# A change to a kernel

A Trainium2 kernel in raw Bass. Each change is traced through the code before it is run; then its result is given, and at the end why.

## The inputs

From the reference program:

~~~python
kernel_name = 'mk_seq_postln_d1_jaxref_r4_af8b33'
~~~

The reference program's inputs, by name, type and shape:

~~~text
L0_attn_x: float32 [8, 1024, 256]
L0_attn_Wq1: float32 [256, 256]
L0_attn_Wq2: float32 [256, 256]
L0_attn_Wk1: float32 [256, 256]
L0_attn_Wk2: float32 [256, 256]
L0_attn_Wv: float32 [512, 256]
L0_attn_Wc: float32 [256, 512]
L0_attn_gn_w: float32 [32]
L0_attn_gn_b: float32 [32]
L0_attn_gamma: float32 [32]
L0_attn_lq1: float32 [16, 1, 1]
L0_attn_lk1: float32 [16, 1, 1]
L0_attn_lq2: float32 [16, 1, 1]
L0_attn_lk2: float32 [16, 1, 1]
L0_ffn_wqkv: float32 [2, 256, 1536]
L0_ffn_q_scale: float32 [2, 64]
L0_ffn_k_scale: float32 [2, 64]
L0_ffn_wo: float32 [2, 512, 256]
L0_ffn_ln_g: float32 [2, 256]
L0_ffn_ln_b: float32 [2, 256]
L0_ffn_w1: float32 [2, 256, 1364]
L0_ffn_b1: float32 [2, 1364]
L0_ffn_w2: float32 [2, 682, 256]
L0_ffn_b2: float32 [2, 256]
~~~

## The kernel

This version passes the check below. Parts that the changes do not touch are left out, as marked.

~~~python
import math
from contextlib import ExitStack
import concourse.bass as bass
from concourse import mybir
F32 = mybir.dt.float32
BF16 = mybir.dt.bfloat16
ALU = mybir.AluOpType
ACT = mybir.ActivationFunctionType
AX_X = mybir.AxisListType.X
P = 128
EPS = 1e-5
NEG = -3.0e38
START = 64
HEADS = 16
HS = 16
VC = 2 * HS
LAMBDA_INIT = 0.8 - 0.6 * math.exp(-0.3 * (12 - 1))
SCALE = 1.0 / math.sqrt(HS)
Q_PARTS = (0, 0, 0, 1, 1, 2)
K_PARTS = (0, 1, 2, 0, 1, 0)
KDIM = HS * len(Q_PARTS)
KALL = KDIM + 2
UNROLL = 4
# ... lines 24 to 28 left out
HB = 6
HP = -(-HID // HB)
NORM_SHIFT = 10
def done(n):
    return n + START
def sent(n):
    return 16 * n + START
def max_pieces():
    out = []
    for r in range(8):
        for c0 in range(0, (r + 1) * P, 512):
            c1 = min(c0 + 512, (r + 1) * P)
            out.append((r, c0, c1 - c0, c1 == (r + 1) * P))
    return out
def halves(kb):
    out = []
    for half in range(2):
        lo, hi = max(kb * P, half * 512), (half + 1) * 512
        if lo < hi:
            out.append((half, lo, hi))
# ... lines 49 to 54 stand in the diff
        top = [nc.sbuf_base]
        def sb(name, shape, dt):
            n = 2 if dt == BF16 else 4
            for x in shape[1:]:
                n *= x
            at = (top[0] + 31) // 32 * 32
            top[0] = at + n
            return nc.alloc_sbuf_tensor_at(name, shape, dt, offset=at)
        def sem(name):
# ... lines 64 to 67 left out
        ps = ctx.enter_context(nc.psum_tensor("ps", [P, 8, 512], F32))
        psb = ps[:, :, :].bitcast(BF16)
        ones = sb("ones", [P, VC], F32)
# ... lines 71 to 77 left out
        causal = sb("causal", [P, 512], F32)
# ... lines 79 to 83 left out
        lam_in = sb("lam_in", [P, 4, HEADS], F32)
        lam_t = sb("lam_t", [P, 2, HEADS], F32)
        nlam = sb("nlam", [P, HEADS, VC], F32)
# ... lines 87 to 89 left out
        qt = sb("qt", [P, UNROLL, 2, 1024], BF16)
        kt = sb("kt", [P, UNROLL, 2, 1024], BF16)
        va = sb("va", [P, 8, 512], F32)
        vs = sb("vs", [P, 2, 8, 2, VC], F32)
        pt = sb("pt", [P, 2, 2, 1024], F32)
        junk = sb("junk", [P, 2, 512], BF16)
        mc = sb("mc", [P, 2, 2, 8], F32)
        mm = sb("mm", [P, 2, 8], F32)
        nm = sb("nm", [P, 2, 2, 8], BF16)
        mt = sb("mt", [32, P], BF16)
        ev = sb("ev", [P, 1024], F32)
# ... lines 101 to 142 left out
        hh = sb("hh", [HP, 2, HB, 512], F32)
# ... lines 144 to 156 left out
        op_ready = [sem(f"op_ready{u}") for u in range(UNROLL)]
        max_full = sem("max_full")
        max_free = sem("max_free")
        mc_done = sem("mc_done")
        mx_done = sem("mx_done")
# ... lines 162 to 165 left out
        masked = sem("masked")
        vs_ready = sem("vs_ready")
        pv_done = sem("pv_done")
        ev_done = sem("ev_done")
        ln_done = sem("ln_done")
        rb_done = sem("rb_done")
        wy_done = sem("wy_done")
# ... lines 173 to 243 left out
        dve_passed = sem("dve_passed")
        pool_passed = sem("pool_passed")
# ... lines 246 to 249 left out
        def _(sp):
            sp.dma_start(wqk[:], d["wqk"]).then_inc(w_ready, 16)
            sp.dma_start(wv[:], d["wv"]).then_inc(w_ready, 16)
            sp.dma_start(lam_in[:], d["lam"]).then_inc(w_ready, 16)
            sp.dma_start(gnp[:], d["gnp"]).then_inc(w_ready, 16)
            sp.dma_start(identf[:], d["identf"]).then_inc(w_ready, 16)
            sp.dma_start(wc[:], d["wc"]).then_inc(w_ready, 16)
            with sp.Fori(0, nb) as b:
                sp.wait_ge(z_done, done(b * 4))
                sp.dma_start(xt[:], d["x"][bass.ds(b, 1)].rearrange("a c p t -> p (a c) t")).then_inc(x_ready, 16)
                def operands(h):
                    u, c, p0 = h % UNROLL, h // 8, HS * (h % 8)
                    sp.wait_ge(low_done, done(b * 16 + 8 * c + 8))
                    sp.wait_ge(st_full, done((b * 16 + h - 3) * 16))
                    for s in range(6):
                        for t, parts, n in ((qt, Q_PARTS, 0), (kt, K_PARTS, 2)):
# ... lines 266 to 272 stand in the diff
                def values_out(h):
                    sp.wait_ge(wy_done, done(b * 16 + h + 1))
                    if h == 0:
                        sp.wait_ge(norm_done, done(b * 2))
                        sp.wait_ge(stored, sent(b * 2))
# ... lines 278 to 289 stand in the diff
                        values_out(h - 1)
                values_out(HEADS - 1)
                for half in range(2):
                    sp.wait_ge(norm_done, done(b * 2 + half + 1))
                    sp.dma_start(d["sx"][bass.ds(b, 1), :, :, half * 512:half * 512 + 512].rearrange("a c p t -> p (a c) t"),
                                 z[:, :, half * 512:half * 512 + 512]).then_inc(stored, 16)
            sp.wait_ge(stored, sent(nb * 2))
            with sp.Fori(0, LAYERS) as l:
                sp.wait_ge(storedb, sent(l * (nb * 2)))
                for t, name in ((wqkv, "wqkv"), (tabc, "tabc"), (scl, "scl"), (wo, "wo"), (w1, "w1"), (w2, "w2"),
                                (lnp, "lnp"), (b1, "b1"), (b2, "b2")):
                    src = d[name] if name == "tabc" else d[name][bass.ds(l, 1)].rearrange("a p n -> p (a n)")
# ... lines 302 to 304 left out
                    sp.dma_start(t[:], src).then_inc(wl_ready, 16)
                def load(b):
                    lb = l * nb + b
                    sp.wait_ge(xs_ready, done(lb))
                    sp.dma_start(xin[:], d["sx"][bass.ds(lb, 1)].rearrange("a c p t -> p (a c) t")).then_inc(xin_ready, 16)
                def store(b):
                    lb = l * nb + b
                    for half in range(2):
                        sp.wait_ge(xo_done, done(lb * 4 + 2 * half + 2))
                        sp.dma_start(d["sx"][bass.ds(lb + nb, 1), :, :, half * 512:half * 512 + 512].rearrange("a c p t -> p (a c) t"),
                                     xo[:, :, half * 512:half * 512 + 512]).then_inc(storedb, 16)
                load(0)
                with sp.Fori(0, nb - 1) as b:
# ... lines 318 to 320 left out
            sp.wait_ge(storedb, sent(LAYERS * nb * 2))
            with sp.Fori(0, nb) as b:
                sp.wait_ge(storedc, sent(b * 2))
                sp.dma_start(zc[:], d["sx"][bass.ds(b + LAYERS * nb, 1)].rearrange("a c p t -> p (a c) t")).then_inc(z_ready, 16)
                sp.dma_start(xin[:], d["sx"][bass.ds(b, 1)].rearrange("a c p t -> p (a c) t")).then_inc(z_ready, 16)
                for half in range(2):
                    sp.wait_ge(norm_done, done(nb * 2 + b * 2 + half + 1))
                    sp.dma_start(d["out"][bass.ds(b, 1), :, :, half * 512:half * 512 + 512].rearrange("a c p t -> p (a c) t"),
                                 zc[:, :, half * 512:half * 512 + 512]).then_inc(storedc, 16)
            sp.wait_ge(storedc, sent(nb * 2))
        @block.tensor
        def _(pe):
            pe.wait_ge(w_ready, sent(N_W))
            pe.wait_ge(const_ready, done(8))
            pe.wait_ge(ident_ready, done(1))
            def feature_norm(k, src, ready):
                for half in range(2):
                    ready(half)
                    for c in range(2):
                        mmi = pe.matmul(ps[:, 4 + half, :], mean_w[:], src[:, c, half * 512:half * 512 + 512],
                                        start=c == 0, stop=c == 1)
                    mmi.then_inc(mean_full, 1)
                for half in range(2):
                    pe.wait_ge(sq_done, done(k * 2 + half + 1))
                    for c in range(2):
                        mmi = pe.matmul(ps[:, 6 + half, :], mean_w[:], sq[:, c, :], start=c == 0, stop=c == 1)
                    mmi.then_inc(var_full, 1)
            with pe.Fori(0, nb) as b:
                h0 = pe.snap(b * HEADS)
                pe.wait_ge(x_ready, sent(b + 1))
                pe.wait_ge(norm_done, done(b * 2))
                for s in range(QKV_SLOTS):
# ... lines 353 to 358 left out
                            pe.wait_ge(rest_done, done(b * 16 + (o if o < 8 else o - 8) + 1))
                    for kc in range(2):
                        if 8 <= s < 16:
                            blk = s - 8
                            mmi = pe.matmul(ps[:, s % 4, :], xt[:, kc, blk * P:(blk + 1) * P], wv[:, kc, :],
                                            start=kc == 0, stop=kc == 1)
                        else:
                            c, n, half = k // 8, k % 8 // 2, k % 2
# ... lines 367 to 385 stand in the diff
                        pe.wait_ge(mrow_ready, sent(2 * g + 2))
                    pe.wait_ge(exp_done, done(g * 16 + 2 * kb + i - 1))
                    for half, lo, hi in halves(kb):
                        mmi = pe.matmul(ps[:, 2 * i + half, lo - half * 512:hi - half * 512],
# ... lines 390 to 436 stand in the diff
                    for f in range(4):
                        mmi = pe.matmul(ps[:, n, :], wc[:, f, oc * P:(oc + 1) * P], ya[:, f, half * 512:half * 512 + 512],
                                        start=f == 0, stop=f == 3)
                    mmi.then_inc(out_full, 1)
                feature_norm(b, z, lambda half: pe.wait_ge(z_done, done(b * 4 + 2 * half + 2)))
            with pe.Fori(0, LAYERS) as l:
                pe.wait_ge(k2_ready, done(4))
                pe.wait_ge(wl_ready, sent((l + 1) * N_L))
                pe.sem_inc(pe_passed, 1)
                with pe.Fori(0, nb) as b:
                    lb = pe.snap(l * nb + b)
                    def project(par, n):
                        for kc in range(2):
                            mmi = pe.matmul(ps[:, n, :], xw[:, par, kc, :], wqkv[:, kc, n * 512:n * 512 + 512],
                                            start=kc == 0, stop=kc == 1)
                        return mmi
# ... lines 453 to 457 left out
                    def values(W, par):
                        pe.wait_ge(vt_done, done(W))
                        project(par, 2).then_inc(v_full, 1)
                    def transpose_qk(W, par):
                        pe.wait_ge(rot_done, done(W + 1))
                        for hp in range(4):
                            mmi = pe.transpose(ps[:, 3, hp * P:(hp + 1) * P],
                                               rr[:, 0, 2 * hp:2 * hp + 2, :].rearrange("p h e -> p (h e)"), identf[:])
                        mmi.then_inc(tq_full, 1)
                        pe.wait_ge(t_read, done(W * 5))
                        for hp in range(4):
                            mmi = pe.transpose(ps[:, 6, hp * P:(hp + 1) * P],
                                               rr[:, 1, 2 * hp:2 * hp + 2, :].rearrange("p h e -> p (h e)"), identf[:])
                        mmi.then_inc(t_full, 1)
                    def scores(W, par, hp, first):
                        if hp == 0:
                            pe.wait_ge(tq_read, done(W + 1))
                            pe.wait_ge(t_read, done(W * 5 + 1))
                        pe.wait_ge(s_read, done(W * 4 + hp - 1))
                        n = P if first else 256
                        for q in range(2):
                            mmi = pe.matmul(ps[:, 4 + hp % 2, q * 256:q * 256 + n], qp[:, q, hp, :],
                                            kp[:, hp, :, :].rearrange("p a k -> p (a k)")[:, 0:n], start=True, stop=True)
                        mmi.then_inc(s_full, 1)
                    def transpose_p(W, par, hp, first):
                        pe.wait_ge(p_ready, done(W * 4 + hp + 1))
                        pe.wait_ge(t_read, done(W * 5 + hp + 1))
                        for q in range(2):
                            for a in range(1 if first else 2):
                                mmi = pe.transpose(ps[:, 6, (2 * q + a) * P:(2 * q + a + 1) * P],
                                                   sm[:, hp % 2, q, a * P:(a + 1) * P], identf[:])
                        mmi.then_inc(t_full, 1)
                    def weigh(W, par, hp, first):
# ... lines 491 to 494 left out
                        for a in range(1 if first else 2):
                            for q in range(2):
                                mmi = pe.matmul(ps[64 * q:64 * q + 64, 7, hp * P:(hp + 1) * P],
# ... lines 498 to 529 left out
                    for n, (oc, half) in enumerate([(0, 0), (1, 0), (0, 1), (1, 1)]):
# ... lines 531 to 533 left out
                        for f in range(4):
                            mmi = pe.matmul(ps[:, n, :], wo[:, f, oc * P:(oc + 1) * P], ot[:, f, half * 512:half * 512 + 512],
                                            start=f == 0, stop=f == 3)
                        mmi.then_inc(wo_full, 1)
                    for half in range(2):
                        pe.wait_ge(xm_done, done(lb * 4 + 2 * half + 2))
                        for kc in range(2):
                            mmi = pe.matmul(ps[:, 4 + half, :], mean_w[:],
# ... lines 542 to 544 left out
                    for half in range(2):
                        pe.wait_ge(fs_done, done(lb * 2 + half + 1))
                        for kc in range(2):
                            mmi = pe.matmul(ps[:, 6 + half, :], mean_w[:], sqf[:, kc, :], start=kc == 0, stop=kc == 1)
                        mmi.then_inc(fv_full, 1)
                    for half in range(2):
                        pe.wait_ge(hn_done, done(lb * 4 + 2 * half + 2))
                        for j in range(HB):
                            k = half * HB + j
                            for a, (full, free) in enumerate(((a_full, hh_done), (g_full, ge_done))):
                                if k >= 2:
                                    pe.wait_ge(free, done(lb * 12 + k - 1))
                                for kc in range(2):
                                    mmi = pe.matmul(ps[0:HP, 2 * a + k % 2, :], w1[:, kc, a, j, :],
                                                    cn[:, kc, half * 512:half * 512 + 512], start=kc == 0, stop=kc == 1)
                                mmi.then_inc(full, 1)
                    for half in range(2):
                        pe.wait_ge(hh_done, done(lb * 12 + (half + 1) * HB))
                        for oc in range(2):
                            for j in range(HB):
                                mmi = pe.matmul(ps[:, 4 + 2 * half + oc, :], w2[:, j, oc * P:(oc + 1) * P], hh[:, half, j, :],
# ... lines 566 to 571 left out
        def _(act):
            act.wait_ge(w_ready, sent(N_W))
            act.wait_ge(const_ready, done(8))
            act.wait_ge(lam_ready, done(1))
            act.activation(lam_t[:, :, :], lam_t[:, :, :], ACT.Exp, scale=-1.0).then_inc(lam_ready, 1)
            def feature_norm(k, src):
                for half in range(2):
# ... lines 579 to 585 left out
                    act.activation(rl[:, :], rl[:, :], ACT.Exp, scale=-0.5).then_inc(rs_done, 1)
            act.preload_act_table_set("natural_log_exp_and_others")
            with act.Fori(0, nb) as b:
                h0 = act.snap(b * HEADS)
                def middle(k):
                    act.wait_ge(rest_done, done(b * 16 + k + 1))
                    c, n, half = k // 8, k % 8 // 2, k % 2
                    act.activation(part[:, 1, n, c, half * 512:half * 512 + 512], rest[:, k % 2, :],
                                   ACT.Copy).then_inc(mid_done, 1)
                for s in range(QKV_SLOTS):
                    act.wait_ge(proj_full, done(b * QKV_SLOTS + s + 1))
                    if 8 <= s < 16:
                        if s == 8:
                            middle(7)
                        act.activation(va[:, s - 8, :], ps[:, s % 4, :], ACT.Copy).then_inc(v_done, 1)
                    else:
                        k = s if s < 8 else s - 8
                        c, n, half = k // 8, k % 8 // 2, k % 2
                        act.activation(part[:, 0, n, c, half * 512:half * 512 + 512], ps[:, s % 4, :],
                                       ACT.Copy).then_inc(high_done, 1)
                        if k % 8:
                            middle(k - 1)
                middle(15)
                def exps(g, kb):
                    for i in range(2):
                        act.wait_ge(st_full, done(g * 16 + 2 * kb + i + 1))
                        if i == 0:
                            act.wait_ge(pv_done, done(g * 8 + kb - 1))
# ... lines 614 to 625 stand in the diff
                def group(g0, first, last):
                    for u in range(UNROLL):
# ... lines 628 to 643 stand in the diff
                act.wait_ge(gl_done, done(b + 1))
                act.activation(gl[:, :], gl[:, :], ACT.Exp, scale=-0.5).then_inc(gr_done, 1)
                feature_norm(b, z)
            act.preload_act_table_set("natural_log_exp_and_others")
            with act.Fori(0, LAYERS) as l:
                act.wait_ge(wl_ready, sent((l + 1) * N_L))
                act.wait_ge(k2_ready, done(4))
                with act.Fori(0, nb) as b:
                    lb = act.snap(l * nb + b)
# ... lines 653 to 655 left out
                    def inverse_norms(W):
                        act.wait_ge(ssc_done, done(W + 1))
                        act.activation(rn[:, :], rn[:, :], ACT.Ln, scale=float(2 ** (2 * NORM_SHIFT))).then_inc(lnq_done, 1)
                        act.wait_ge(lnq_done, done(W + 1))
                        act.activation(rn2[:, :], rn[:, :], ACT.Exp, scale=-0.5).then_inc(rn_done, 1)
                    def values(W, par):
                        act.wait_ge(v_full, done(W + 1))
                        act.wait_ge(o_full, done(W * 4))
                        act.activation(vt[:, par, :], ps[:, 2, :], ACT.Copy).then_inc(vt_done, 1)
                    def place_qk(W, par):
                        act.wait_ge(tq_full, done(W + 1))
                        for q in range(2):
                            rows = slice(64 * q, 64 * q + 64)
                            i = act.activation(qp[rows, q, :, :], ps[rows, 3, :].rearrange("p (a k) -> p a k", a=4), ACT.Copy)
                        i.then_inc(tq_read, 1)
                        act.wait_ge(t_full, done(W * 5 + 1))
                        act.activation(kp[:, :, par, :], ps[:, 6, :].rearrange("p (a k) -> p a k", a=4), ACT.Copy).then_inc(t_read, 1)
                    def exps(W, hp, first):
                        act.wait_ge(s_read, done(W * 4 + hp + 1))
                        n = P if first else 256
                        for q in range(2):
                            i = act.activation(sm[:, hp % 2, q, 0:n], sm[:, hp % 2, q, 0:n], ACT.Exp, scale=-1.0,
                                               bias=mxw[:, hp, q:q + 1], accum_out=sumw[:, hp, q:q + 1])
                        i.then_inc(e_done, 1)
                    def place_p(W, hp, first):
# ... lines 681 to 683 left out
                        act.activation(ptw[:, hp % 2, :, :].rearrange("p (q a) k -> p q a k", q=2)[:, :, 0:n, :],
                                       ps[:, 6, :].rearrange("p (q a k) -> p q a k", q=2, a=2)[:, :, 0:n, :],
                                       ACT.Copy).then_inc(t_read, 1)
                    def attend(W, par, first=False, last=False):
                        if not last:
# ... lines 689 to 713 left out
                    for half in range(2):
# ... lines 715 to 725 left out
                        for kc in range(2):
                            act.activation(cn[:, kc, half * 512:half * 512 + 512], cn[:, kc, half * 512:half * 512 + 512],
                                           ACT.Identity, scale=lnp[:, 0, kc:kc + 1], bias=lnp[:, 1, kc:kc + 1]).then_inc(hn_done, 1)
# ... lines 729 to 735 left out
        def _(dve):
            dve.memset(mc[:, :, :, :], NEG).then_inc(const_ready, 1)
            dve.memset(kt[96:128, :, :, :], -1.0).then_inc(const_ready, 1)
            dve.wait_ge(w_ready, sent(N_W))
            dve.tensor_copy(ident_b[:], identf[:]).then_inc(ident_ready, 1)
            dve.tensor_tensor(lam_t[:, :, :], lam_in[:, 0:2, :], lam_in[:, 2:4, :], ALU.mult).then_inc(lam_ready, 1)
            dve.wait_ge(lam_ready, done(2))
            dve.tensor_scalar(lam_t[:, :, :], lam_t[:, :, :], 1.0, None, ALU.add).then_inc(lam_ready, 1)
# ... lines 744 to 748 left out
            dve.tensor_scalar(nlam[:, :, :], lam_t[:, 0, :].unsqueeze(2).broadcast_to([P, HEADS, VC]),
                              -LAMBDA_INIT, None, ALU.add).then_inc(lam_ready, 1)
            dve.tensor_tensor(gsc[:, :], gnp[:, 0:2], gnp[:, 2:3].broadcast_to([P, 2]), ALU.mult).then_inc(lam_ready, 1)
            dve.wait_ge(lam_ready, done(7))
            dve.tensor_scalar(gsc[:, :], gsc[:, :], 1.0 - LAMBDA_INIT, None, ALU.mult).then_inc(lam_ready, 1)
            dve.wait_ge(lam_ready, done(8))
            dve.wait_ge(const_ready, done(8))
            def feature_norm(k, src):
                for half in range(2):
                    zh = src[:, :, half * 512:half * 512 + 512]
                    dve.wait_ge(mean_full, done(k * 2 + half + 1))
                    dve.tensor_tensor(zh, zh, ps[:, 4 + half, :].unsqueeze(1).broadcast_to([P, 2, 512]),
                                      ALU.subtract).then_inc(cen_done, 1)
                for half in range(2):
                    zh = src[:, :, half * 512:half * 512 + 512]
                    dve.wait_ge(rs_done, done(k * 2 + half + 1))
                    dve.tensor_tensor(zh, zh, rl[:, :].unsqueeze(1).broadcast_to([P, 2, 512]),
                                      ALU.mult).then_inc(norm_done, 1)
            with dve.Fori(0, nb) as b:
                h0 = dve.snap(b * HEADS)
                for k in range(16):
                    s = k if k < 8 else k + 8
                    c, n, half = k // 8, k % 8 // 2, k % 2
                    dve.wait_ge(high_done, done(b * 16 + k + 1))
# ... lines 773 to 821 stand in the diff
                for j in range(4):
                    dve.tensor_tensor(ya[:, j, :], ya[:, j, :], yb[:, j, :], ALU.add).then_inc(ysum_done, 1)
                    dve.wait_ge(ysum_done, done(b * 4 + j + 1))
                    for half in range(2):
                        dve.bn_stats(bs[:, j, half, :], ya[:, j, half * 512:half * 512 + 512]).then_inc(bn_done, 1)
                    dve.wait_ge(bn_done, done(b * 8 + 2 * j + 2))
                    dve.sem_inc(dve_passed, 1)
                    dve.bn_aggr(mv[:, j, :], bs[:, j, :, :].rearrange("p a s -> p (a s)")).then_inc(bnag_done, 1)
                dve.wait_ge(gr_done, done(b + 1))
                dve.tensor_scalar(ga[:, :], gl[:, :], gsc[:, 0:1], None, ALU.mult).then_inc(ga_done, 1)
                dve.wait_ge(ga_done, done(b + 1))
                dve.tensor_tensor(gb[:, :], mv[:, :, 0], ga[:, :], ALU.mult).then_inc(gt_done, 1)
                dve.wait_ge(gt_done, done(b + 1))
                dve.tensor_scalar(gb[:, :], gb[:, :], -1.0, gsc[:, 1:2], ALU.mult, ALU.add).then_inc(gb_done, 1)
                dve.wait_ge(gb_done, done(b + 1))
                for j in range(4):
                    dve.tensor_scalar(ya[:, j, :], ya[:, j, :], ga[:, j:j + 1], gb[:, j:j + 1],
                                      ALU.mult, ALU.add).then_inc(yn_done, 1)
                for n, (oc, half) in enumerate([(0, 0), (1, 0), (0, 1), (1, 1)]):
                    dve.wait_ge(out_full, done(b * 4 + n + 1))
                    dve.tensor_tensor(z[:, oc, half * 512:half * 512 + 512], ps[:, n, :],
                                      xt[:, oc, half * 512:half * 512 + 512], ALU.add).then_inc(z_done, 1)
                feature_norm(b, z)
            with dve.Fori(0, LAYERS) as l:
                dve.wait_ge(wl_ready, sent((l + 1) * N_L))
                dve.wait_ge(k2_ready, done(4))
                dve.tensor_tensor(tab[:, :, :, :].rearrange("p w a e -> p w (a e)"), tabc[:, :, :, :].rearrange("p w a e -> p w (a e)"),
                                  scl[:, :, :].rearrange("p a e -> p (a e)").unsqueeze(1).broadcast_to([P, WIN, 4 * LD]),
                                  ALU.mult).then_inc(tab_done, 1)
                dve.wait_ge(tab_done, done(l + 1))
                dve.sem_inc(dve_passed, 1)
                with dve.Fori(0, nb) as b:
                    lb = dve.snap(l * nb + b)
                    W0 = dve.snap(lb * WIN)
                    dve.wait_ge(xin_ready, sent(lb + 1))
                    dve.tensor_copy(xs[:, :, 1:1025], xin[:, :, :]).then_inc(xs_ready, 1)
                    def norms(W):
                        dve.wait_ge(sqw_done, done(W + 1))
                        dve.reduce_sum(rn[:, :], sqw[:, :].rearrange("p (h e) -> p h e", e=LD), AX_X).then_inc(ssq_done, 1)
                        dve.wait_ge(ssq_done, done(W + 1))
                        dve.tensor_scalar(rn[:, :], rn[:, :], 1e-24, None, ALU.max).then_inc(ssc_done, 1)
                    def rotate(w, W, k):
                        src = ps[:, 0:2, :].rearrange("p a (h e) -> p a h e", e=LD)
                        t = tab[:, bass.ds(w, 1), :, :].rearrange("p w (a s) e -> p (w a) s e", s=2)
# ... lines 866 to 870 left out
                        else:
# ... lines 872 to 874 left out
                            lo, frm = (0, 32) if k == 1 else (32, 0)
# ... lines 876 to 888 left out
                    def normalise(W, hp, first):
                        dve.wait_ge(e_done, done(W * 4 + hp + 1))
                        dve.reciprocal(sumw[:, hp, :], sumw[:, hp, :]).then_inc(rc_done, 1)
                        dve.wait_ge(rc_done, done(W * 4 + hp + 1))
                        n = P if first else 256
                        for q in range(2):
                            i = dve.tensor_scalar(sm[:, hp % 2, q, 0:n], sm[:, hp % 2, q, 0:n], sumw[:, hp, q:q + 1], None, ALU.mult)
                        i.then_inc(p_ready, 1)
# ... lines 897 to 926 left out
                    for n, (oc, half) in enumerate([(0, 0), (1, 0), (0, 1), (1, 1)]):
                        dve.wait_ge(wo_full, done(lb * 4 + n + 1))
                        xh = xs[:, oc, 1 + half * 512:1 + half * 512 + 512]
                        dve.tensor_tensor(xh, ps[:, n, :], xh, ALU.add).then_inc(xm_done, 1)
# ... lines 931 to 937 left out
                    for half in range(2):
                        ch = cn[:, :, half * 512:half * 512 + 512]
                        dve.wait_ge(fr_done, done(lb * 2 + half + 1))
                        dve.tensor_tensor(ch, ch, rlf[:, :].unsqueeze(1).broadcast_to([P, 2, 512]), ALU.mult).then_inc(fn_done, 1)
                    for k in range(2 * HB):
                        dve.wait_ge(a_full, done(lb * 12 + k + 1))
                        dve.wait_ge(ge_done, done(lb * 12 + k + 1))
                        dve.scalar_tensor_tensor(hh[:, k // HB, k % HB, :], ps[0:HP, k % 2, :], b1[:, 0, k % HB:k % HB + 1],
                                                 ge[:, k % 2, :], ALU.add, ALU.mult).then_inc(hh_done, 1)
                    dve.wait_ge(storedb, sent(lb * 2))
                    for half in range(2):
                        for oc in range(2):
                            dve.wait_ge(w2_full, done(lb * 4 + half * 2 + oc + 1))
                            dve.scalar_tensor_tensor(xo[:, oc, half * 512:half * 512 + 512], ps[:, 4 + 2 * half + oc, :],
                                                     b2[:, oc:oc + 1], xs[:, oc, 1 + half * 512:1 + half * 512 + 512],
                                                     ALU.add, ALU.add).then_inc(xo_done, 1)
                    dve.wait_ge(xo_done, done(lb * 4 + 4))
            with dve.Fori(0, nb) as b:
                dve.wait_ge(z_ready, sent(b * 2 + 2))
                dve.tensor_tensor(zc[:], zc[:], xin[:], ALU.add).then_inc(zsum_done, 1)
                feature_norm(b + nb, zc)
        @block.gpsimd
        def _(pool):
            for s in counters:
                pool.sem_inc(s, START)
            pool.memset(ones[:], 1.0).then_inc(const_ready, 1)
            pool.memset(mean_w[:], 1.0 / 256).then_inc(const_ready, 1)
            pool.memset(eps_c[:], EPS).then_inc(const_ready, 1)
            pool.memset(causal[:], 0.0).then_inc(const_ready, 1)
            pool.memset(junk[:], 0.0).then_inc(const_ready, 1)
            pool.wait_ge(const_ready, done(7))
            pool.affine_select(out=causal[:], in_=causal[:], compare_op=ALU.is_ge, fill=NEG, base=512 - P,
                               pattern=[[-1, 512]], channel_multiplier=1).then_inc(const_ready, 1)
            pool.wait_ge(lam_ready, done(8))
            with pool.Fori(0, nb) as b:
                h0 = pool.snap(b * HEADS)
                for k in range(16):
                    c, n, half = k // 8, k % 8 // 2, k % 2
# ... lines 976 to 989 stand in the diff
                        for kb in range(8):
                            pool.wait_ge(exp_done, done(g * 16 + 2 * kb + 2))
                            pool.sem_inc(pool_passed, 1)
# ... lines 993 to 1000 stand in the diff
            pool.wait_ge(stored, sent(nb * 2))
            pool.memset(window[:], 0.0).then_inc(k2_ready, 1)
            pool.memset(qp[:], 0.0).then_inc(k2_ready, 1)
            pool.memset(xs[:, :, 0:1], 0.0).then_inc(k2_ready, 1)
            pool.wait_ge(k2_ready, done(3))
            for par in range(2):
                own, prev = window[:, par, par * P:(par + 1) * P], window[:, par, (1 - par) * P:(2 - par) * P]
                pool.affine_select(out=own, in_=own, compare_op=ALU.is_ge, fill=NEG, base=0,
                                   pattern=[[-1, P]], channel_multiplier=1)
                i = pool.affine_select(out=prev, in_=prev, compare_op=ALU.is_ge, fill=NEG, base=0,
                                       pattern=[[1, P]], channel_multiplier=-1)
            i.then_inc(k2_ready, 1)
            with pool.Fori(0, LAYERS) as l:
                with pool.Fori(0, nb) as b:
                    W0 = pool.snap((l * nb + b) * WIN)
                    def combine(W):
                        pool.wait_ge(ra_done, done(W * 3 + 3))
                        flat = lambda t: t[:, :, :, :].rearrange("p a h e -> p (a h e)")
                        pool.tensor_tensor(flat(rr), flat(ra), flat(rr), ALU.add).then_inc(rsum_done, 1)
# ... lines 1020 to 1022 left out
                        pool.tensor_tensor(r3, r3, rn2[:, :].unsqueeze(2).broadcast_to([P, 2 * LHEADS, LD]),
                                           ALU.mult).then_inc(rot_done, 1)
                    def tokens(w, W, par):
                        pool.wait_ge(v_full, done(W - 1))
                        pool.sem_inc(pool_passed, 1)
                        for kc in range(2):
                            i = pool.tensor_copy(xw[:, par, kc, :], xs[:, kc, bass.ds(w * P + (1 - kc), P)])
# ... lines 1030 to 1033 left out
                    with pool.Fori(0, WIN // 2 - 1) as j:
                        w = pool.snap(j * 2)
                        W = pool.snap(W0 + w)
# ... lines 1037 to 1044 left out
    half = np.arange(0, LD, 2, dtype=f)
# ... lines 1046 to 1058 left out
def layouts(inp):
# ... lines 1060 to 1086 left out
    qs, ks = f["ffn_q_scale"], f["ffn_k_scale"]
# ... lines 1088 to 1110 left out
~~~

## The check

Each version is built for the chip and then run in the instruction-level simulator with its race detector on. The run must end, and the outputs must be finite and agree with the reference within bounds. A version can fail by a data race, a semaphore race, a deadlock, NaN or inf, wrong values, a read of memory that it has not written, or a refusal by the build. The simulator fills memory that was never written with NaN and refuses most reads of bytes that still belong to an earlier tile.

## Change 1, to the kernel above

~~~diff
--- before.py
+++ after.py
@@ -49,6 +49,13 @@
     return out
 PIECES = max_pieces()
 SLOTS = 2 * len(PIECES) + 1
+BESIDE = (4, 4, 3, 3, 3, 2, 2, 3)
+T_AT = 6
+AHEAD = 2 * SLOTS - 1
+def slot_of(k):
+    return k + (k >= T_AT)
+def bank_of(slot):
+    return 6 + slot % 2
 QKV_SLOTS = 24
 def program(nc, d, nb):
     with ExitStack() as ctx:
@@ -266,7 +273,8 @@
                             sp.dma_start(t[HS * s:HS * (s + 1), u, :, :],
                                          part[p0:p0 + HS, parts[s], n:n + 2, c, :]).then_inc(op_ready[u], 16)
                 def max_rows(h):
-                    sp.wait_ge(max_free, done((b * 16 + h + 1) * SLOTS))
+                    slot = SLOTS - 1 if h == 0 else AHEAD + (h - 1) * SLOTS + (T_AT if h < HEADS - 1 else 0)
+                    sp.wait_ge(max_free, done(b * HEADS * SLOTS + slot + 1))
                     for a in range(2):
                         sp.dma_start(qt[KDIM + a:KDIM + a + 1, h % UNROLL, :, :].rearrange("p i (k q) -> p (i k) q", q=P),
                                      mt[16 * a:16 * a + 16, :]).then_inc(mrow_ready, 16)
@@ -278,12 +286,12 @@
                     for a, t in ((0, ya), (1, yb)):
                         sp.dma_start(t[VC * (h % 4):VC * (h % 4 + 1), h // 4, :],
                                      wy[32 * a:32 * a + 32, h % 2, :]).then_inc(y_ready[h % 2], 16)
-                operands(0)
-                operands(1)
+                for h in range(3):
+                    operands(h)
                 max_rows(0)
                 for h in range(HEADS):
-                    if h + 2 < HEADS:
-                        operands(h + 2)
+                    if h + 3 < HEADS:
+                        operands(h + 3)
                     if h + 1 < HEADS:
                         max_rows(h + 1)
                     if h:
@@ -367,19 +375,18 @@
                             mmi = pe.matmul(ps[:, s % 4, :], wqk[:, kc, n, c, :], xt[:, kc, half * 512:half * 512 + 512],
                                             start=kc == 0, stop=kc == 1)
                     mmi.then_inc(proj_full, 1)
-                def maxima(g, slot0, u, ks):
-                    for k in ks:
-                        r, c0, w, _ = PIECES[k % 12]
-                        i = k // 12
-                        if k == 0:
-                            pe.wait_ge(op_ready[u], sent((g - u) * 3 + 12))
-                        pe.wait_ge(max_free, done(slot0 + k - 1))
-                        pe.matmul(ps[:, 6 + (u + k) % 2, 0:w], qt[0:KDIM, u, i, r * P:(r + 1) * P],
-                                  kt[0:KDIM, u, i, c0:c0 + w], start=True, stop=True).then_inc(max_full, 1)
-                def max_transpose(g, slot0, u):
+                def piece(g, u, k, slot, parity):
+                    r, c0, w, _ = PIECES[k % 12]
+                    i = k // 12
+                    if k == 0:
+                        pe.wait_ge(op_ready[u], sent((g - u) * 3 + 12))
+                    pe.wait_ge(max_free, done(slot - 1))
+                    pe.matmul(ps[:, bank_of(parity), 0:w], qt[0:KDIM, u, i, r * P:(r + 1) * P],
+                              kt[0:KDIM, u, i, c0:c0 + w], start=True, stop=True).then_inc(max_full, 1)
+                def max_transpose(g, slot, parity):
                     pe.wait_ge(nm_done, done(g + 1))
-                    pe.wait_ge(max_free, done(slot0 + 24 - 1))
-                    pe.transpose(psb[0:32, 6 + u % 2, 0:P], nm[:, :, :, :].rearrange("p a i k -> p (a i k)"),
+                    pe.wait_ge(max_free, done(slot - 1))
+                    pe.transpose(psb[0:32, bank_of(parity), 0:P], nm[:, :, :, :].rearrange("p a i k -> p (a i k)"),
                                  ident_b[:]).then_inc(max_full, 1)
                 def scores(g, u, kb, i):
                     if kb == 0 and i == 0:
@@ -390,47 +397,56 @@
                                         kt[0:KALL, u, i, kb * P:(kb + 1) * P], qt[0:KALL, u, i, lo:hi],
                                         start=True, stop=True)
                     mmi.then_inc(st_full, 1)
-                def values(g, u, kb):
+                def values(g, u, kb, n):
+                    half, lo, hi = halves(kb)[n]
                     if kb == 0:
-                        pe.wait_ge(ev_done, done(g))
-                        pe.wait_ge(vs_ready, done(g + 1))
-                    pe.wait_ge(masked, done(g * 8 + kb + 1))
-                    for half, lo, hi in halves(kb):
-                        for q in range(4):
-                            i = q % 2
-                            w = vs[:, u % 2, kb, i, :] if q < 2 else ones[:]
-                            mmi = pe.matmul(ps[32 * q:32 * q + 32, 4 + half, lo - half * 512:hi - half * 512], w,
-                                            pt[:, kb % 2, i, lo:hi], start=kb == 0, stop=kb == 4 * half + 3)
-                    mmi.then_inc(pv_done, 1)
+                        pe.wait_ge(ev_done, done(g * 2 + (half - 1)))
+                    if n == 0:
+                        if kb == 0:
+                            pe.wait_ge(vs_ready, done(g + 1))
+                        pe.wait_ge(masked, done(g * 8 + kb + 1))
+                    for q in range(4):
+                        i = q % 2
+                        w = vs[:, u % 2, kb, i, :] if q < 2 else ones[:]
+                        mmi = pe.matmul(ps[32 * q:32 * q + 32, 4 + half, lo - half * 512:hi - half * 512], w,
+                                        pt[:, kb % 2, i, lo:hi], start=kb == 0, stop=kb == 4 * half + 3)
+                    if n == len(halves(kb)) - 1:
+                        mmi.then_inc(pv_done, 1)
                 def group(g0, slots, last):
                     for u in range(UNROLL):
-                        g, more = g0 + u, not (last and u == UNROLL - 1)
-                        nxt, un, sn = g + 1, (u + 1) % UNROLL, slots + (u + 1) * SLOTS
+                        g = g0 + u
+                        nxt, un = g + 1, (u + 1) % UNROLL
+                        one = not (last and u == UNROLL - 1)
+                        two = not (last and u >= UNROLL - 2)
+                        slot, parity, k = slots + u * SLOTS, 1 + u, 0
                         for kb in range(8):
-                            if more and kb < 4:
-                                maxima(nxt, sn, un, range(6 * kb, 6 * kb + 3))
-                            if more and kb == 5:
-                                max_transpose(nxt, sn, un)
+                            steps = [(values, (g, u, kb, n)) for n in range(len(halves(kb)))]
                             if kb < 7:
-                                scores(g, u, kb + 1, 0)
-                            elif more:
-                                scores(nxt, un, 0, 0)
-                            if more and kb < 4:
-                                maxima(nxt, sn, un, range(6 * kb + 3, 6 * kb + 6))
-                            if kb < 7:
-                                scores(g, u, kb + 1, 1)
-                            elif more:
-                                scores(nxt, un, 0, 1)
-                            values(g, u, kb)
-                maxima(h0, h0 * SLOTS, 0, range(24))
-                max_transpose(h0, h0 * SLOTS, 0)
+                                steps = [(scores, (g, u, kb + 1, 0)), (scores, (g, u, kb + 1, 1))] + steps
+                            elif one:
+                                steps = [(scores, (nxt, un, 0, 0)), (scores, (nxt, un, 0, 1))] + steps
+                            if one and not two and kb == 1:
+                                max_transpose(nxt, slot, parity)
+                            for n, (step, args) in enumerate(steps):
+                                step(*args)
+                                while two and k < sum(BESIDE[:kb]) + BESIDE[kb] * (n + 1) // len(steps):
+                                    if k == T_AT:
+                                        max_transpose(nxt, slot + k, parity + k)
+                                    piece(g + 2, (u + 2) % UNROLL, k, slot + slot_of(k), parity + slot_of(k))
+                                    k += 1
+                first = pe.snap(h0 * SLOTS)
+                for k in range(24):
+                    piece(h0, 0, k, first + k, k)
+                max_transpose(h0, first + 24, 24)
+                for k in range(24):
+                    piece(h0 + 1, 1, k, first + (SLOTS + k), SLOTS + k)
                 scores(h0, 0, 0, 0)
                 scores(h0, 0, 0, 1)
                 with pe.Fori(0, HEADS // UNROLL - 1) as j:
                     g0 = pe.snap(b * HEADS + j * UNROLL)
-                    group(g0, pe.snap(g0 * SLOTS), False)
+                    group(g0, pe.snap(g0 * SLOTS + AHEAD), False)
                 g0 = pe.snap(b * HEADS + HEADS - UNROLL)
-                group(g0, pe.snap(g0 * SLOTS), True)
+                group(g0, pe.snap(g0 * SLOTS + AHEAD), True)
                 for n, (oc, half) in enumerate([(0, 0), (1, 0), (0, 1), (1, 1)]):
                     if n == 0:
                         pe.wait_ge(yn_done, done(b * 4 + 4))
@@ -614,12 +630,13 @@
                         act.activation(pt[:, kb % 2, i, kb * P:1024],
                                        ps[:, 2 * i:2 * i + 2, :].rearrange("p a q -> p (a q)")[:, kb * P:1024],
                                        ACT.Exp, scale=SCALE).then_inc(exp_done, 1)
-                def copy_out(g):
-                    act.wait_ge(pv_done, done(g * 8 + 8))
-                    act.wait_ge(wy_done, done(g))
-                    act.activation(ev[:, :], ps[:, 4:6, :].rearrange("p a q -> p (a q)"), ACT.Copy).then_inc(ev_done, 1)
+                def copy_out(g, half):
+                    act.wait_ge(pv_done, done(g * 8 + 4 * half + 4))
+                    if half == 0:
+                        act.wait_ge(wy_done, done(g))
+                    act.activation(ev[:, half * 512:half * 512 + 512], ps[:, 4 + half, :], ACT.Copy).then_inc(ev_done, 1)
                 def invert(g):
-                    act.wait_ge(ev_done, done(g + 1))
+                    act.wait_ge(ev_done, done(g * 2 + 2))
                     act.activation(rb[:, :], ev[64:128, :], ACT.Ln).then_inc(ln_done, 1)
                     act.wait_ge(ln_done, done(g + 1))
                     act.activation(rb[:, :], rb[:, :], ACT.Exp, scale=-1.0).then_inc(rb_done, 1)
@@ -628,16 +645,17 @@
                         g = g0 + u
                         for kb in range(8):
                             exps(g, kb)
-                            if not (first and u == 0):
-                                if kb == 0:
-                                    copy_out(g - 1)
-                                if kb == 1:
-                                    invert(g - 1)
+                            if kb == 5:
+                                copy_out(g, 0)
+                            if kb == 0 and not (first and u == 0):
+                                copy_out(g - 1, 1)
+                            if kb == 1 and not (first and u == 0):
+                                invert(g - 1)
                 group(h0, True, False)
                 with act.Fori(1, HEADS // UNROLL) as j:
                     group(act.snap(b * HEADS + j * UNROLL), False, False)
                 g = act.snap(b * HEADS + HEADS - 1)
-                copy_out(g)
+                copy_out(g, 1)
                 invert(g)
                 act.wait_ge(bnag_done, done(b * 4 + 4))
                 act.activation(gl[:, :], mv[:, :, 1], ACT.Ln, bias=eps_c[:, 0:1]).then_inc(gl_done, 1)
@@ -773,49 +791,67 @@
                     dve.wait_ge(low_done, done(b * 16 + k - 1))
                     dve.tensor_tensor(rest[:, k % 2, :], ps[:, s % 4, :], part[:, 0, n, c, half * 512:half * 512 + 512],
                                       ALU.subtract).then_inc(rest_done, 1)
-                def maxima(g, slot0, u):
-                    for k in range(24):
-                        r, c0, w, diag = PIECES[k % 12]
-                        i, bank = k // 12, 6 + (u + k) % 2
-                        dve.wait_ge(max_full, done(slot0 + k + 1))
-                        if k == 0:
-                            dve.wait_ge(mx_done, done(g))
-                        into = mc[:, i, c0 // 512, r:r + 1]
-                        if diag:
-                            dve.wait_ge(max_free, done(slot0 + k - 1))
-                            dve.sem_inc(dve_passed, 1)
-                            ins = dve.tensor_tensor_reduce(out=junk[:, bank - 6, 0:w], in0=ps[:, bank, 0:w],
-                                                           in1=causal[:, 512 - w:512], scale=1.0, scalar=NEG,
-                                                           op0=ALU.add, op1=ALU.max, accum_out=into)
-                        else:
-                            ins = dve.reduce_max(into, ps[:, bank, 0:w], AX_X)
-                        ins.then_inc(max_free, 1)
-                    dve.wait_ge(max_free, done(slot0 + 24))
+                def piece(g, k, slot, parity):
+                    r, c0, w, diag = PIECES[k % 12]
+                    i, bank = k // 12, bank_of(parity)
+                    dve.wait_ge(max_full, done(slot + 1))
+                    if k == 0:
+                        dve.wait_ge(mx_done, done(g))
+                    into = mc[:, i, c0 // 512, r:r + 1]
+                    if diag:
+                        dve.wait_ge(max_free, done(slot - 1))
+                        dve.sem_inc(dve_passed, 1)
+                        ins = dve.tensor_tensor_reduce(out=junk[:, bank - 6, 0:w], in0=ps[:, bank, 0:w],
+                                                       in1=causal[:, 512 - w:512], scale=1.0, scalar=NEG,
+                                                       op0=ALU.add, op1=ALU.max, accum_out=into)
+                    else:
+                        ins = dve.reduce_max(into, ps[:, bank, 0:w], AX_X)
+                    ins.then_inc(max_free, 1)
+                def two_parts(g, slot):
+                    dve.wait_ge(max_free, done(slot + 1))
                     dve.tensor_tensor(mm[:, :, :], mc[:, :, 0, :], mc[:, :, 1, :], ALU.max).then_inc(mx_done, 1)
                     dve.wait_ge(mx_done, done(g + 1))
                     dve.tensor_copy(nm[:, 0, :, :], mm[:, :, :]).then_inc(mc_done, 1)
                     dve.wait_ge(mc_done, done(g + 1))
                     dve.tensor_tensor(nm[:, 1, :, :], mm[:, :, :], nm[:, 0, :, :], ALU.subtract).then_inc(nm_done, 1)
-                    dve.wait_ge(max_full, done(slot0 + 25))
+                def copy_maxima(g, slot, parity):
+                    dve.wait_ge(max_full, done(slot + 1))
                     dve.wait_ge(mrow_ready, sent(2 * g))
-                    dve.tensor_copy(mt[:, :], psb[0:32, 6 + u % 2, 0:P]).then_inc(max_free, 1)
+                    dve.tensor_copy(mt[:, :], psb[0:32, bank_of(parity), 0:P]).then_inc(max_free, 1)
                 def normalise(g, u):
                     dve.wait_ge(rb_done, done(g + 1))
                     dve.wait_ge(y_ready[u % 2], sent(g - u % 2))
                     dve.tensor_tensor(wy[:, u % 2, :], ev[0:64, :], rb[:, :], ALU.mult).then_inc(wy_done, 1)
-                maxima(h0, dve.snap(h0 * SLOTS), 0)
+                first = dve.snap(h0 * SLOTS)
+                for k in range(24):
+                    piece(h0, k, first + k, k)
+                two_parts(h0, first + 23)
+                copy_maxima(h0, first + 24, 24)
+                for k in range(24):
+                    piece(h0 + 1, k, first + (SLOTS + k), SLOTS + k)
+                two_parts(h0 + 1, first + (SLOTS + 23))
                 def heads(g0, slots, first, last):
                     for u in range(UNROLL):
-                        if not (last and u == UNROLL - 1):
-                            maxima(g0 + u + 1, slots + (u + 1) * SLOTS, (u + 1) % UNROLL)
-                        if not (first and u == 0):
-                            normalise(g0 + (u - 1), (u + 1) % 2)
-                heads(h0, dve.snap(h0 * SLOTS), True, False)
+                        g = g0 + u
+                        slot, parity = slots + u * SLOTS, 1 + u
+                        if not (last and u >= UNROLL - 2):
+                            for k in range(24):
+                                if k == T_AT:
+                                    copy_maxima(g + 1, slot + k, parity + k)
+                                if k == T_AT + 4 and not (first and u == 0):
+                                    normalise(g - 1, (u + 1) % 2)
+                                piece(g + 2, k, slot + slot_of(k), parity + slot_of(k))
+                            two_parts(g + 2, slot + 24)
+                        else:
+                            if u == UNROLL - 2:
+                                copy_maxima(g + 1, slot, parity)
+                            normalise(g - 1, (u + 1) % 2)
+                heads(h0, dve.snap(h0 * SLOTS + AHEAD), True, False)
                 with dve.Fori(1, HEADS // UNROLL - 1) as j:
                     g0 = dve.snap(b * HEADS + j * UNROLL)
-                    heads(g0, dve.snap(g0 * SLOTS), False, False)
+                    heads(g0, dve.snap(g0 * SLOTS + AHEAD), False, False)
                 g0 = dve.snap(b * HEADS + HEADS - UNROLL)
-                heads(g0, dve.snap(g0 * SLOTS), False, True)
+                heads(g0, dve.snap(g0 * SLOTS + AHEAD), False, True)
                 normalise(g0 + UNROLL - 1, 1)
                 for p in range(2):
                     dve.wait_ge(y_ready[p], sent((b + 1) * HEADS))
@@ -976,14 +1012,18 @@
                     pool.wait_ge(mid_done, done(b * 16 + k + 1))
                     pool.tensor_tensor(part[:, 2, n, c, half * 512:half * 512 + 512], rest[:, k % 2, :],
                                        part[:, 1, n, c, half * 512:half * 512 + 512], ALU.subtract).then_inc(low_done, 1)
-                def place_values(g, h, par):
-                    pool.wait_ge(pv_done, done((g - 1) * 8))
-                    pool.sem_inc(pool_passed, 1)
-                    pool.tensor_copy(vs[:, par, :, 0, :], va[:, :, bass.ds(h * VC, VC)])
-                    pool.tensor_tensor(vs[:, par, :, 1, :], va[:, :, bass.ds(h * VC, VC)],
-                                       nlam[:, bass.ds(h, 1), :].broadcast_to([P, 8, VC]), ALU.mult).then_inc(vs_ready, 1)
+                def place_values(g, h, par, i):
+                    v = va[:, :, bass.ds(h * VC, VC)]
+                    if i == 0:
+                        pool.wait_ge(pv_done, done((g - 1) * 8))
+                        pool.sem_inc(pool_passed, 1)
+                        pool.tensor_copy(vs[:, par, :, 0, :], v)
+                    else:
+                        pool.tensor_tensor(vs[:, par, :, 1, :], v, nlam[:, bass.ds(h, 1), :].broadcast_to([P, 8, VC]),
+                                           ALU.mult).then_inc(vs_ready, 1)
                 pool.wait_ge(v_done, done(b * 8 + 8))
-                place_values(h0, 0, 0)
+                place_values(h0, 0, 0, 0)
+                place_values(h0, 0, 0, 1)
                 def heads(g0, hh, last):
                     for u in range(UNROLL):
                         g = g0 + u
@@ -993,8 +1033,8 @@
                             diag = pt[:, kb % 2, :, kb * P:(kb + 1) * P]
                             pool.affine_select(out=diag, in_=diag, compare_op=ALU.is_ge, fill=0.0, base=0,
                                                pattern=[[0, 2], [1, P]], channel_multiplier=-1).then_inc(masked, 1)
-                            if kb == 2 and not (last and u == UNROLL - 1):
-                                place_values(g + 1, hh + u + 1, (u + 1) % 2)
+                            if kb < 2 and not (last and u == UNROLL - 1):
+                                place_values(g + 1, hh + u + 1, (u + 1) % 2, kb)
                 with pool.Fori(0, HEADS // UNROLL - 1) as j:
                     heads(pool.snap(b * HEADS + j * UNROLL), pool.snap(j * UNROLL), False)
                 heads(pool.snap(b * HEADS + HEADS - UNROLL), HEADS - UNROLL, True)
~~~

### Trace

1. Hunks in order.
 - Constants: BESIDE, T_AT=6, AHEAD=49, `slot_of`, `bank_of`.
 - SP `max_rows`: new `max_free` target, reading `mt` and writing `qt` rows 96-97.
 - SP prologue and loop: operands run three heads ahead (`qt`, `kt`, `op_ready`).
 - PE `piece`/`max_transpose`: banks 6 and 7, `max_full`, `max_free`, `nm_done`.
 - PE `values` split by half: banks 4 and 5, `ev_done`, `vs_ready`, `masked`, `pv_done`.
 - PE `group`: maxima of head g+2 interleaved with the work of head g.
 - ACT `copy_out` per half: `ev`, `ev_done`, `wy_done`; `invert` target doubled.
 - DVE `piece`, `two_parts`, `copy_maxima`, and `normalise` placed at k=10.
 - Pool `place_values` split over kb 0 and 1: `vs`, `vs_ready`.

2. Slot totals. `max_pieces` gives one piece for each r<4 and two for each r in 4..7, so 12; two maps make 24 and SLOTS=25. Head 0 takes slots 0..23 and its transpose 24; head 1's pieces take 25..48; AHEAD=49 is next. Iteration g then uses 25 slots: pieces 0..5 at +0..5, transpose of g+1 at +6, pieces 6..23 at +7..24. Iterations 0..13 end at 49+350-1=398. At u=2 of the last group the lone transpose of head 15 takes slot 349+50=399. The total is 400=16*25, so the next b starts at `h0 * SLOTS`.

3. Bank parity. The group base is 49+100j, odd, and u*25 flips parity with u, so `parity = 1 + u` matches. Slot 398 has parity 2+24, bank 6; slot 399 has parity 3, bank 7. Both PE and DVE compute the bank with the same arguments. Slot s waits for `max_free` of s-1 increments, which frees slot s-2, the last user of that bank.

4. Do all 24 pieces get issued? BESIDE sums to 24. For kb<4 `halves` has two entries, so four steps; from kb=4 there are three. At the last step `BESIDE[kb]*len//len` gives the full quota: kb 0 issues k=0..3, kb 1 k=4..7 with the transpose ahead of k=6, kb 2 k=8..10, and kb 7 ends at 24. DVE runs the same slot order.

5. SP targets. h=0: slot 24, wait for 25. h=1: 49+0+6=55, matching iteration 0's transpose. h=14: 49+325+6=380, iteration 13's. h=15: 49+350=399, the lone one. All match `copy_maxima`. Could `mt` be overwritten under the DMA? `copy_maxima(g+1)` waits for `mrow_ready` at sent(2(g+1)), the full completions of both DMAs of every earlier head.

6. Do operands three ahead overwrite live rows? operands(h+3) writes slot (h+3)%4, last held by head h-1, and waits for `st_full` of heads through h-1. Scores of that head follow its pieces on PE. `max_rows(h)` writes the same slot's extra rows only after operands(h) passed that wait on SP. Across b, operands(2) waits for (16b-1)*16, covering head 14 of the previous b. `op_ready[u]` expects 12 DMAs per use; `(g-u)*3+12` is exact for head g+2, whose u argument is (u+2)%4.

7. `nm`, `mm`, `mc`. `two_parts(g+2)` rewrites `nm` at the end of iteration g. The reader is the transpose of g+1 at slot +6; DVE passes `max_full` for it in `copy_maxima(g+1)` first. That transpose waited for `nm_done` of g+1, closing the reuse of `mm` too. In the prologue `copy_maxima(h0)` sits between the two `two_parts` calls. `mc` is rewritten at k=0 after `mx_done` shows the previous head's merge done. `two_parts` waits for slot+24+1 increments, every piece included. `junk` reuses its half after slot s-2, guarded by the `max_free` wait.

8. Values by half. For kb>=4, lo>=512, so half 0 disappears and bank 4 is final at kb=3, when `pv_done` is 8g+4. `copy_out(g, 0)` waits for exactly that and reads bank 4 while PE writes bank 5; the Trainium skill's PSUM page says different banks run clean. `values(g,u,0,0)` waits for 2g-1, the previous head's half 0 copied; n=1 waits for 2g, half 1 copied. The increment rides on the last matmul of kb; the same page says PE matmuls complete in program order, so the earlier half is covered.

9. `ev` and `rb`. `copy_out(g, 0)` may overwrite `ev` while `normalise(g-1)` reads it? `act.wait_ge(wy_done, done(g))` requires heads through g-1 normalised. Half 1 follows on ACT, after the wait has passed. `invert(g)` needs 2g+2, both copies; its rewrite of `rb` is behind the same `wy_done` wait.

10. Cycle search. ACT after exps(g,5) waits for `wy_done`, so for DVE's `normalise(g-1)` at k=10. That needs `rb_done` from `invert(g-1)` after exps(g,1), whose scores PE issues at kb=0, and `copy_out(g-1,1)`, whose values are issued at the end of iteration g-1. PE's k=12 is held until DVE passes k=10, but it lies in kb=3, after those scores. DVE reaches k=10 using PE work through kb=2, none needing exps past kb=3. `y_ready` needs values_out of head g-3, issued at SP h=g-2, behind max_rows(g-1) of iteration g-2. No loop appears.

11. Tail. At u=2, PE issues the transpose at kb=1; `nm_done` for head 15 came from `two_parts` at u=1. DVE does `copy_maxima(15)`, then normalise(13); u=3 does normalise(14); normalise(15) follows. ACT's copy_out(15,0) needs `wy_done` of 15 heads, met by normalise(14) once invert(14) ran after exps(15,1). Scores of head 15 need max_rows(15), SP's h=14, behind nothing later.

12. Pool. At kb=0, `place_values(g+1)` waits for `pv_done` 8g: head g-1, last user of that `vs` parity, is finished. From Pool its values need only masks and a `vs_ready` increment already issued there, so moving the wait from kb=2 to kb=0 does not hang. Part 1 at kb=1 writes after that wait, and raises `vs_ready`. Does it imply part 0 landed? Each core serves its own 16 partitions in order, and the later instruction finishes on all eight, as the GPSIMD page of the Trainium skill describes. PE sees one increment per head, as `done(g + 1)` expects.

13. Borders of b. The next b's values in bank 4 follow `norm_done`, which lies behind the mean reads; banks 6 and 7 likewise. No buffer grows. Operand forms are those of the old instructions, save the `ev` copy split into two 512-column halves.

14. Weighing: every count matched. The riskiest access is `copy_out(g, 0)`, early into `ev` and out of bank 4 in mid-head; `pv_done` 8g+4, `wy_done` g and the new 2g-1/2g waits on PE close it. Left-out lines, such as the list of counters, are not touched. The forecast is a pass, the residual risk being an ordering the race detector treats more strictly.

Verdict before the run: it passes the check (chance of passing: 90 in 100).

### Result

The version passed the check.

## Why change 1 passed

A near version deadlocked:

~~~text
DeadlockException: Deadlock detected!
simulate(): machine quiescent with 21 timeline(s) still parked — deadlock:
  Core 0: PE waits for ACT, ACT waits for PE.
  The program has branches, so an instruction said to be still to come may never run.
  Core 0: PE is stuck at I-1248 (Matmult, kernel.py:411): ev_done (Sem126) is 64 and must be >= 65. ACT I-4158 (Activation, kernel.py:637) would add 1, but comes 20 instructions after I-4114, where ACT is stuck; 15 more instructions would add to it.
[cut]
~~~

From that version to this one:

~~~diff
--- before.py
+++ after.py
@@ -401,5 +401,5 @@
                     half, lo, hi = halves(kb)[n]
                     if kb == 0:
-                        pe.wait_ge(ev_done, done(g * 2 + half))
+                        pe.wait_ge(ev_done, done(g * 2 + (half - 1)))
                     if n == 0:
                         if kb == 0:
~~~

The likeliest break is the half-wise wait at the head of `values`: `pe.wait_ge(ev_done, done(g * 2 + (half - 1)))`. ACT raises `ev_done` twice a head, first half 0, then half 1. Before PE restarts bank 4 for head g it needs head g-1's half 0 copied, 2g-1 increments. Bank 5 needs its half 1 copied, 2g. The line asks exactly that, so PE never waits on the current head.

The near version asked 2g and 2g+1. At g=0, half 1, that is one increment, 65 after START=64, which is what the message shows PE stuck on: `ev_done` at 64. The first instruction that could raise it is `copy_out(g, 0)` of the same head; the 15 others that the message counts come later on ACT. ACT issues it after `exps(g, kb)` at kb=5 and waits there for `pv_done` at 8g+4. PE is still at kb=0 and has issued scores only through kb=1. ACT is therefore stuck earlier, likely on `st_full` for kb=2. Each waits for the other, as "PE waits for ACT, ACT waits for PE" says. The rule, read from the code and confirmed by the message: a wait that frees a bank must cover the previous user's release, and not ask for one that follows the waiter's own later work.

On a chip. No chip run of this version is shown, and a pass in the simulator leaves that open.

The trace in hindsight. The forecast was right. Step 8 decided it: the waits 2g-1 and 2g match two `ev_done` increments a head in the order half 0, half 1. Step 10 closed the rest by following `wy_done`, `rb_done` and `y_ready` without finding a loop. Recounted: SLOTS=25, AHEAD=49, slots 398 and 399, the SP targets 55, 380 and 399, the BESIDE sum 24, and PE's k=12 behind DVE's k=10. The result settles, for the simulator, the doubt in step 14 about a stricter race detector. The remark there that the left-out counter list is untouched carries no weight in the verdict.

To carry over. When a PSUM release is split into several increments a head, recount each wait on the reusing engine for the first head: it must cover the releases of the previous user, in the order the releasing engine issues them, and ask for none that follows the waiter's own later work.
